# A change to a kernel

A Trainium2 kernel in Tile. Each change is traced through the code before it is run; then its result is given, and at the end why.

## The inputs

The reference program's inputs, by name, type and shape:

~~~text
x: float32 [8, 256, 32, 32]
L0_conv_g1: float32 [256]
L0_conv_b1: float32 [256]
L0_conv_wq: float32 [256, 256]
L0_conv_bq: float32 [256]
L0_conv_wk: float32 [256, 256]
L0_conv_bk: float32 [256]
L0_conv_wv: float32 [1024, 256]
L0_conv_bv: float32 [1024]
L0_conv_wp: float32 [256, 1024]
L0_conv_bp: float32 [256]
L0_conv_g2: float32 [256]
L0_conv_b2: float32 [256]
L0_conv_w1: float32 [1024, 256]
L0_conv_bb1: float32 [1024]
L0_conv_w2: float32 [256, 1024]
L0_conv_bb2: float32 [256]
L1_conv_w1: float32 [64, 256]
L1_conv_bn1_g: float32 [64]
L1_conv_bn1_b: float32 [64]
L1_conv_bn1_m: float32 [64]
L1_conv_bn1_v: float32 [64]
L1_conv_woff: float32 [27, 64, 3, 3]
L1_conv_boff: float32 [27]
L1_conv_w2: float32 [64, 64, 3, 3]
L1_conv_dcn_b: float32 [64]
L1_conv_bn2_g: float32 [64]
L1_conv_bn2_b: float32 [64]
L1_conv_bn2_m: float32 [64]
L1_conv_bn2_v: float32 [64]
L1_conv_w3: float32 [256, 64]
L1_conv_bn3_g: float32 [256]
L1_conv_bn3_b: float32 [256]
L1_conv_bn3_m: float32 [256]
L1_conv_bn3_v: float32 [256]
L2_conv_weights: float32 [256, 256, 3, 3]
L2_conv_gamma: float32 [256]
L2_conv_beta: float32 [256]
L3_conv_w_cv1: float32 [128, 256, 3, 3]
L3_conv_bn1_g: float32 [128]
L3_conv_bn1_b: float32 [128]
L3_conv_bn1_m: float32 [128]
L3_conv_bn1_v: float32 [128]
L3_conv_w_dw: float32 [128, 1, 3, 3]
L3_conv_b_dw: float32 [128]
L3_conv_ln_g: float32 [128]
L3_conv_ln_b: float32 [128]
L3_conv_w_inp: float32 [128, 128]
L3_conv_b_inp: float32 [128]
L3_conv_w_off: float32 [128, 72]
L3_conv_b_off: float32 [72]
L3_conv_w_msk: float32 [128, 36]
L3_conv_b_msk: float32 [36]
L3_conv_w_out: float32 [128, 256]
L3_conv_b_out: float32 [256]
L3_conv_bn2_g: float32 [256]
L3_conv_bn2_b: float32 [256]
L3_conv_bn2_m: float32 [256]
L3_conv_bn2_v: float32 [256]
~~~

## The kernel

This version passes the check below. Parts that the changes do not touch are left out, as marked.

~~~python
from contextlib import ExitStack
import concourse.bass as bass
import concourse.tile as tile
from concourse import mybir
from concourse.masks import make_identity
from concourse._compat import with_exitstack
F32 = mybir.dt.float32
BF16 = mybir.dt.bfloat16
I32 = mybir.dt.int32
I16 = mybir.dt.int16
AF = mybir.ActivationFunctionType
ALU = mybir.AluOpType
AX = mybir.AxisListType
PSUM = bass.MemoryType.PSUM
DRAM = bass.MemoryType.DRAM
P = 128
C = 256
H = W = 32
N = H * W
HALF = N // 2
NT = N // P
EPS = 1e-5
NH, KD, HD = 16, 16, 64
DH, HID = NH * HD, 1024
PW = W + 1
PF = 1152
NCH = PF // P
TR = PW * PW
CORNERS = [(0, 0), (0, 1), (1, 0), (1, 1)]
CB = 64
K2 = 9
G3, GC = 4, 32
GK = G3 * K2
VW = W + 2
VF = (H + 4) * VW + 4
SB = 10
SR = SB * 3 * G3
QP = N // 4
_COLS = [
    ("g1", 2), ("b1", 2), ("bq", 4), ("bk", 4), ("bp", 2), ("g2", 2), ("b2", 2), ("bb1", 8), ("bb2", 2),
    ("bn_g", 7), ("bn_b", 7), ("bn_m", 7), ("bn_v", 7),
    ("boff", 1), ("dcn_b", 1), ("gamma", 2), ("beta", 2),
    ("b_dw", 1), ("ln_g", 1), ("ln_b", 1), ("w_dw", 9), ("b_out", 2),
]
COL, NCOL = {}, 0
for _name, _n in _COLS:
    COL[_name] = NCOL
    NCOL += _n
BN_L1A, BN_L1B, BN_L1C, BN_L3A, BN_L3B = 0, 1, 2, 4, 5
def interior(flat, rows=H, row0=0):
    o = (row0 + 1) * PW
    return flat[:, o : o + rows * PW].rearrange("c (r w) -> c r w", w=PW)[:, :, 1 : W + 1]
def tap(flat, t, rows, row0):
    o = (row0 + t // 3) * PW + t % 3
    return flat[:, o : o + rows * PW].rearrange("c (r w) -> c r w", w=PW)[:, :, 0:W]
def window(flat, sx, sy, rows=H, row0=0):
    o = (row0 + sy) * VW + sx
    return flat[:, o : o + rows * VW].rearrange("c (r w) -> c r w", w=VW)[:, :, 0:W]
def pixels(ap):
# ... lines 60 to 76 stand in the diff
        n = 0
        while True:
            best = None
            for engine, ps in waiting.items():
                for p in ps:
                    start = max(busy.get(engine, 0.0), p["ready"])
                    for r in set(p["take"]):
                        k = p["take"].count(r)
                        start = max(start, sorted(self.free[r])[k - 1]) if len(self.free[r]) >= k else float("inf")
                    key = start, p["rank"]
                    if best is None or key < best[0]:
                        best = key, p
            if best is None:
                break
            (start, _), p = best
            assert start < float("inf")
# ... lines 93 to 99 stand in the diff
            for q in p["then"]:
                q["ready"] = max(q["ready"], end + p["lag"])
                q["left"] -= 1
                if not q["left"]:
                    waiting.setdefault(q["engine"], []).append(q)
            if emit and p["f"]:
                p["f"]()
            n += 1
        assert n == len(self.pieces)
        return max(busy.values())
@with_exitstack
def conv_seq_kernel(ctx: ExitStack, tc: tile.TileContext, d: dict, out: bass.AP):
    nc = tc.nc
    x_in = d["x"]
    B = x_in.shape[0]
    const = ctx.enter_context(tc.tile_pool(name="const", bufs=1))
    dram = ctx.enter_context(tc.tile_pool(name="dram", bufs=1, space=DRAM))
    x = const.tile([P, 2, B, N], F32, name="x")
    for b in range(B):
        nc.sync.dma_start(x[:, :, b, :], x_in[b].rearrange("(t p) h w -> p t (h w)", p=P))
    ident = const.tile([P, P], F32, name="ident")
    make_identity(nc, ident)
    eps = const.tile([P, 1], F32, name="eps")
    nc.vector.memset(eps, EPS)
    vec = const.tile([P, NCOL], F32, name="vec")
    nc.scalar.dma_start(vec, d["vec"])
    def col(name, i=0, n=1, p=P):
        o = COL[name] + i
        return vec[:p, o : o + n]
    bn_s = const.tile([P, 7], F32, name="bn_s")
    bn_t = const.tile([P, 7], F32, name="bn_t")
    nc.scalar.activation(bn_s, col("bn_v", 0, 7), AF.Sqrt, bias=eps)
    nc.vector.reciprocal(bn_s, bn_s)
    nc.vector.tensor_mul(bn_s, bn_s, col("bn_g", 0, 7))
    nc.vector.tensor_mul(bn_t, bn_s, col("bn_m", 0, 7))
    nc.vector.tensor_sub(bn_t, col("bn_b", 0, 7), bn_t)
    shift_dcn = const.tile([P, 1], F32, name="shift_dcn")
    nc.vector.tensor_mul(shift_dcn, bn_s[:, BN_L1B : BN_L1B + 1], col("dcn_b"))
    nc.vector.tensor_add(shift_dcn, shift_dcn, bn_t[:, BN_L1B : BN_L1B + 1])
    shift_out = const.tile([P, 2], F32, name="shift_out")
    nc.vector.tensor_mul(shift_out, bn_s[:, BN_L3B : BN_L3B + 2], col("b_out", 0, 2))
    nc.vector.tensor_add(shift_out, shift_out, bn_t[:, BN_L3B : BN_L3B + 2])
    stats = const.tile([P, 3, 2, B * 2, 6], F32, name="stats")
    mv = const.tile([P, 3, 2, 2], F32, name="mv")
    def batch_norm(i, gamma, beta, pre=None):
        for t in range(2):
            nc.vector.bn_aggr(mv[:, i, t, :], stats[:, i, t, :, :].rearrange("p n s -> p (n s)"))
        mean, var = mv[:, i, :, 0], mv[:, i, :, 1]
        s = const.tile([P, 2], F32, name=f"norm_s{i}")
        t_ = const.tile([P, 2], F32, name=f"norm_t{i}")
        if pre is not None:
            nc.vector.tensor_mul(var, var, pre)
            nc.vector.tensor_mul(var, var, pre)
            nc.vector.tensor_mul(mean, mean, pre)
        nc.scalar.activation(s, var, AF.Sqrt, bias=eps)
        nc.vector.reciprocal(s, s)
# ... lines 156 to 158 left out
        if pre is not None:
            nc.vector.tensor_mul(s, s, pre)
        return s, t_
    wide = const.tile([P, 2, HID], F32, name="wide")
    with ExitStack() as s0:
# ... lines 164 to 166 left out
        for dst, name in ((wq, "wqT"), (wk, "wkT")):
# ... lines 168 to 178 left out
        for dst, name in ((bq4, "bq"), (bk, "bk")):
# ... lines 180 to 202 left out
        sp = s0.enter_context(tc.tile_pool(name="a_s", bufs=2))
# ... lines 204 to 281 left out
            ps = ps_s.tile([P, HALF], F32, name="sc")
# ... lines 283 to 285 left out
        avs, sums = {}, {}
# ... lines 287 to 307 left out
        rows = {}
# ... lines 309 to 348 left out
        work = {}
# ... lines 350 to 395 left out
        with tc.manual_schedule(engines={mybir.EngineType.PE, mybir.EngineType.Activation, mybir.EngineType.DVE, mybir.EngineType.Pool}):
# ... lines 397 to 406 left out
    acc_d = dram.tile([B, P, 2, N], I16, name="acc_d")
    scaling = const.tile([P, 2], F32, name="scaling")
    with ExitStack() as s1_:
# ... lines 410 to 441 left out
        ws = w.tile([P, 2, 9, C], BF16, name="ws")
# ... lines 443 to 445 left out
        sb = s1_.enter_context(tc.tile_pool(name="b_sb", bufs=2))
        hp = s1_.enter_context(tc.tile_pool(name="b_h", bufs=10))
        one = s1_.enter_context(tc.tile_pool(name="b_one", bufs=1))
        gp = s1_.enter_context(tc.tile_pool(name="b_g", bufs=3))
        pm = s1_.enter_context(tc.tile_pool(name="b_pm", bufs=2, space=PSUM))
        po = s1_.enter_context(tc.tile_pool(name="b_po", bufs=1, space=PSUM))
        pl = s1_.enter_context(tc.tile_pool(name="b_pl", bufs=3, space=PSUM))
        pw = s1_.enter_context(tc.tile_pool(name="b_pw", bufs=1, space=PSUM))
        pc = s1_.enter_context(tc.tile_pool(name="b_pc", bufs=1, space=PSUM))
# ... lines 455 to 457 left out
        work = Order(y=2, pm=2, hid=10, po=1, pl=3, idx=2, wts=2, g=3, near=2, samp=2, pc=1, ac=2)
        T = {}
        def piece(key, engine, time, rank, after, f, *args, take=(), give=(), lag=Order.LAG):
            T[key] = work.add(engine, time, rank, [T[a] for a in after if a in T], lambda: f(*args), take, give, lag)
# ... lines 462 to 628 left out
                sts[b] = one.tile([P, 4, N], F32, name="st"), one.tile([P, HALF], F32, name="st8")
# ... lines 630 to 674 left out
        def convolve_copy(b, o, h):
            ac = sb.tile([P, HALF], I16, name="ac")
# ... lines 677 to 684 left out
        for b in range(B):
            r = 100 * b
            for h in range(2):
                piece(("y", b, h), "DVE", 1.1, r, [("y", b - 1 + h, 1 - h)], normed, b, h, take=["y"])
                for i in range(8):
                    k = b, h, i
                    last = [("h", b, h, i - 1)] if i else [("h", b, 0, 7)] if h else [("o", 0, 1, 1, 1)] if b == 1 else [("h", b - 1, 1, 7)]
# ... lines 692 to 694 left out
                for t in range(2):
                    for i in range(2):
                        after = [("c", b, h, j) for j in range(4 * i, 4 * i + 4)]
                        before = ("o", b, h, t, 0) if i else ("o", b, h, 0, 1) if t else ("o", b - 1 + h, 1 - h, 1, 1)
                        piece(
                            ("o", b, h, t, i), "PE", 3.5, r - 10, [*after, before], mlp_out, b, h, t, i,
                            take=[] if i else ["po"], give=["hid"] * 4 * t,
# ... lines 702 to 716 left out
            piece(("pc", b), "DVE", 5.5, r, [("pm", b)], places_cells, b, take=["idx", "wts"], give=["pl"])
            for t in range(NT):
                piece(("g", b, t), "POOL", 11.25, NT * b + t, [("pc", b), ("tw", b)], gather, b, t,
                      take=["g"], give=["idx"] if t == NT - 1 else [], lag=3.0)
                piece(("n", b, t), "ACT", 0.2, -300, [("pc", b)] + [("n", b - (t == 0), (t - 1) % NT)], near_weights, b, t, take=["near"])
                for i in range(2):
                    take = ["samp"] if t % 2 == i == 0 else []
                    give = ["g", "near"] + ["wts"] * (t == NT - 1) if i else []
                    after = [("s", b, t, 0)] if i else [("g", b, t), ("n", b, t), ("s", b - (t == 0), (t - 1) % NT, 1)]
                    piece(("s", b, t, i), "DVE", (3.7, 3.15)[i], -200, after, sample, b, t, i, take=take, give=give)
                if t % 2:
                    u = t // 2
                    for j in range(3):
                        give = ["samp"] if j == 2 else []
                        piece(("u", b, u, j), "PE", (1.1, 1.1, 0.6)[j], -400, [("s", b, t if j else t - 1, 1), ("u", b, u, j - 1)], turn, b, u, j, take=["pl"], give=give)
                        piece(("uc", b, u, j), "ACT", (0.6, 0.6, 0.36)[j], -400, [("u", b, u, j), ("k", b - 1)], turn_copy, b, u, j, give=["pl"])
            piece(("k", b), "PE", 5.4, -400, [("uc", b, u, j) for u in range(4) for j in range(3)], contract, b, take=["pl"])
            piece(("kr", b), "ACT", 0.8, -400, [("k", b), ("e", b - 1, 0), ("e", b - 1, 1)], contract_relu, b, give=["pl"])
            for t in range(2):
                piece(("e", b, t), "PE", 1.2, -400, [("kr", b)], expand, b, t, take=["pl"] * 2)
                piece(("ea", b, t), "DVE", 1.45, -300, [("e", b, t)], expand_add, b, t, give=["pl"] * 2)
                piece(("er", b, t), "ACT", 1.15, -300, [("ea", b, t)], expand_relu, b, t)
        for b in range(B):
            for t in range(2):
                piece(("x", b, t), "ACT", 1.05, -100, [("er", b, t)] + [("v", b - 2, o, h) for o, h in halves], sign, b, t)
            for o, h in halves:
                k = b, o, h
                piece(("v", *k), "PE", 3.9, 100 * b + 330, [("x", b, 0), ("x", b, 1), ("p", min(b + 4, B - 1))], convolve, *k, take=[("pc", "pl")[b == B - 1]])
                piece(("vs", *k), "DVE", 0.7, -500, [("v", *k)], convolve_stats, *k)
                piece(("vc", *k), "ACT", 0.6, -300, [("vs", *k)], convolve_copy, *k, take=["ac"], give=[("pc", "pl")[b == B - 1]])
                piece(("vd", *k), "SP", 0.4, 0, [("vc", *k)], lambda: None, give=["ac"])
        with tc.manual_schedule(engines={mybir.EngineType.PE, mybir.EngineType.Activation, mybir.EngineType.DVE, mybir.EngineType.Pool}):
            s2, t2 = batch_norm(1, col("g2", 0, 2), col("b2", 0, 2))
            work.run()
        s3, t3 = batch_norm(2, col("gamma", 0, 2), col("beta", 0, 2), pre=scaling)
    with ExitStack() as s3_:
        w = s3_.enter_context(tc.tile_pool(name="d_w", bufs=1))
        wc = w.tile([P, 2, 9, P], F32, name="wc")
        nc.sync.dma_start(wc, d["l3_wcv1"].rearrange("(t p) k o -> p t k o", p=P))
        winp = w.tile([P, P], F32, name="winp")
        nc.sync.dma_start(winp, d["l3_winp"])
        wout = w.tile([P, C], F32, name="wout")
        nc.sync.dma_start(wout, d["l3_wout"])
        binp = w.tile([P, 1], F32, name="binp")
        nc.sync.dma_start(binp, d["l3_binp"].unsqueeze(1))
        wom0 = w.tile([P, 3 * GK], F32, name="wom0")
        nc.sync.dma_start(wom0, d["l3_wom"])
        bom0 = w.tile([P, 3 * GK], F32, name="bom0")
        nc.sync.dma_start(bom0, d["l3_bom"].partition_broadcast(P))
        wom = w.tile([P, 3 * GK], F32, name="wom")
        bom = w.tile([P, 3 * GK], F32, name="bom")
        for src, dst in ((wom0, wom), (bom0, bom)):
            for i in range(2):
                nc.vector.tensor_copy(
                    dst[:, i * GK : (i + 1) * GK].rearrange("p (k g) -> p g k", g=G3),
                    src[:, i : 2 * GK : 2].rearrange("p (g k) -> p g k", k=K2),
                )
            nc.vector.tensor_copy(
                dst[:, 2 * GK :].rearrange("p (k g) -> p g k", g=G3), src[:, 2 * GK :].rearrange("p (g k) -> p g k", k=K2),
            )
        center = w.tile([P, P], F32, name="center")
# ... lines 778 to 959 stand in the diff
        nc.tensor.transpose(ps[:1, :P], most, ident)
        far = const.tile([1, 1], F32, name="far")
        nc.vector.tensor_reduce(far, ps[:1, :P], AX.X, ALU.max)
        nc.vector.tensor_scalar(far, far, 1.0, None, ALU.is_gt)
        flag = const.tile([1, 1], I32, name="flag")
        nc.vector.tensor_copy(flag, far)
    with tc.If(nc.values_load(flag[0:1, 0:1]) > 0):
        with ExitStack() as s3_:
            w = s3_.enter_context(tc.tile_pool(name="d_w", bufs=1))
            wc = w.tile([P, 2, 9, P], F32, name="wc")
            nc.sync.dma_start(wc, d["l3_wcv1"].rearrange("(t p) k o -> p t k o", p=P))
            winp = w.tile([P, P], F32, name="winp")
            nc.sync.dma_start(winp, d["l3_winp"])
            wom = w.tile([P, 3 * GK], F32, name="wom")
            nc.sync.dma_start(wom, d["l3_wom"])
            wout = w.tile([P, C], F32, name="wout")
            nc.sync.dma_start(wout, d["l3_wout"])
            binp = w.tile([1, P], F32, name="binp")
            nc.sync.dma_start(binp, d["l3_binp"].unsqueeze(0))
            inside = w.tile([1, PF], F32, name="inside")
            nc.sync.dma_start(inside, d["inside"].unsqueeze(0))
            bom = w.tile([P, 3 * GK], F32, name="bom")
            nc.sync.dma_start(bom, d["l3_bom"].partition_broadcast(P))
            grid = w.tile([P, NT, GK, 2], F32, name="grid3")
            nc.sync.dma_start(grid, d["grid3"])
            first = w.tile([P, GK], F32, name="first")
            nc.sync.dma_start(first, d["first"].partition_broadcast(P))
            mean_w = w.tile([P, P], F32, name="mean_w")
            nc.vector.memset(mean_w, 1.0 / P)
            xpad = w.tile([P, 2, PF], F32, name="xpad")
            nc.gpsimd.memset(xpad, 0.0)
            h3s = [w.tile([P, PF], F32, name=f"h3_{i}") for i in range(2)]
            for t in h3s:
                nc.gpsimd.memset(t, 0.0)
            sb = s3_.enter_context(tc.tile_pool(name="d_sb", bufs=2))
            one = s3_.enter_context(tc.tile_pool(name="d_one", bufs=1))
            gp = s3_.enter_context(tc.tile_pool(name="d_g", bufs=6))
            pp = s3_.enter_context(tc.tile_pool(name="d_ps", bufs=8, space=PSUM))
            def bank3():
                return pp.tile([P, 512], F32, name="ps")
            def l3_front(b):
                for t in range(2):
                    nc.scalar.copy(interior(xpad[:, t, :]), pixels(x[:, t, b, :]))
                h3 = h3s[b % 2]
                for h in range(2):
                    ps = bank3()
                    n = 0
                    for t in range(2):
                        for k in range(9):
                            nc.tensor.matmul(
                                ps, wc[:, t, k, :], tap(xpad[:, t, :], k, H // 2, h * H // 2), start=n == 0, stop=n == 17,
                            )
                            n += 1
                    nc.scalar.activation(
                        interior(h3, H // 2, h * H // 2), pixels(ps), AF.Silu,
                        bias=bn_t[:, BN_L3A : BN_L3A + 1], scale=bn_s[:, BN_L3A : BN_L3A + 1],
                    )
                v = sb.tile([P, NCH, P], F32, name="v3")
                for c0 in range(0, NCH, 4):
                    c1_ = min(c0 + 4, NCH)
                    ps = bank3()
                    for ch in range(c0, c1_):
                        dst = ps[:, (ch - c0) * P : (ch - c0 + 1) * P]
# ... lines 1023 to 1025 left out
                table = dram.tile([G3 * TR, 4 * GC], F32, name=f"table3_{b}")
# ... lines 1027 to 1029 left out
                dw = one.tile([P, N], F32, name="dw")
                dwv = pixels(dw)
                nc.vector.tensor_scalar(dwv, tap(h3, 0, H, 0), col("w_dw", 0), col("b_dw"), ALU.mult, ALU.add)
                for k in range(1, 9):
                    nc.vector.scalar_tensor_tensor(dwv, tap(h3, k, H, 0), col("w_dw", k), dwv, ALU.mult, ALU.add)
                ge = one.tile([P, N], F32, name="ge")
                for h in range(2):
                    cols = slice(h * HALF, (h + 1) * HALF)
# ... lines 1038 to 1040 left out
                    sq = sb.tile([P, HALF], F32, name="sq")
# ... lines 1042 to 1048 left out
                om = one.tile([P, NT, 3 * GK], F32, name="om")
# ... lines 1050 to 1059 left out
                mask = one.tile([P, NT, GK], F32, name="mask")
                top = one.tile([P, NT, G3], F32, name="top")
# ... lines 1062 to 1099 left out
                    res = sb.tile([P, 2, HALF], F32, name="res")
# ... lines 1101 to 1126 left out
    def cols(a, n):
        p = np.zeros(n * P, f)
        p[: a.size] = a
        return p.reshape(n, P).T
# ... lines 1131 to 1143 left out
    row, column = pix // W, pix % W
# ... lines 1145 to 1180 left out
~~~

## The check

Each version is built for the chip and then run in the instruction-level simulator with its race detector on. The run must end, and the outputs must be finite and agree with the reference within bounds. A version can fail by a data race, a semaphore race, a deadlock, NaN or inf, wrong values, a read of memory that it has not written, or a refusal by the build. The simulator fills memory that was never written with NaN and refuses most reads of bytes that still belong to an earlier tile. Tile gives a tile its slot at its first write; tiles of one tag take their slots in the order in which the code first writes them, while other ready work may be reordered; a deadlock over slots is found when the kernel is built. The race detector takes semaphore waits and drains, with what follows from them, as order. Queue order serves between TensorE's matmuls and transposes, except in the row-tile case below; on another engine it does not order a compute instruction's write after an earlier compute instruction's read, whatever the distance. It also counts as data races, when nothing orders them, two engines on one PSUM bank and 32-partition quadrant, reads included; two matmuls from different row tiles of one tiling mode into one bank and quadrant; and two Pool instructions in which different Q7 cores both read or both write the same 16 partitions, the cores being counted from each operand's start partition. A wait on an engine's compute instruction covers its earlier compute instructions. Most reads of SBUF or PSUM bytes last written under another tensor's name are refused, padding included.

## Change 1, to the kernel above

~~~diff
--- before.py
+++ after.py
@@ -60,17 +60,21 @@
     return ap.rearrange("c (r w) -> c r w", w=W)
 class Order:
     LAG = 0.15
+    TABLE = 1.28
     def __init__(self, **rings):
         self.pieces, self.free = [], {r: [0.0] * n for r, n in rings.items()}
-    def add(self, engine, time, rank, after, f=None, take=(), give=(), lag=LAG):
-        p = dict(engine=engine, time=time, rank=rank, f=f, take=take, give=give, lag=lag, then=[], left=0, ready=0.0)
+    def add(self, engine, time, rank, after, f=None, take=(), give=(), lag=LAG, kind=None):
+        p = dict(
+            engine=engine, time=time, rank=rank, f=f, take=take, give=give, lag=lag, kind=kind,
+            then=[], left=0, ready=0.0,
+        )
         for q in after:
             q["then"].append(p)
             p["left"] += 1
         self.pieces.append(p)
         return p
     def run(self, emit=True):
-        busy, waiting = {}, {}
+        busy, waiting, table = {}, {}, None
         for p in self.pieces:
             if not p["left"]:
                 waiting.setdefault(p["engine"], []).append(p)
@@ -93,7 +97,11 @@
             waiting[p["engine"]].remove(p)
             for r in p["take"]:
                 self.free[r].remove(min(self.free[r]))
-            end = busy[p["engine"]] = start + p["time"]
+            end = start + p["time"]
+            if p["kind"]:
+                end += self.TABLE * (table != p["kind"])
+                table = p["kind"]
+            busy[p["engine"]] = end
             p["start"] = start
             for r in p["give"]:
                 self.free[r].append(end + self.LAG)
@@ -778,182 +786,338 @@
         nc.vector.tensor_scalar_add(center, ident, -1.0 / P)
         mean_w = w.tile([P, 32], F32, name="mean_w")
         nc.vector.memset(mean_w, 1.0 / P)
-        ones3 = w.tile([P, P], F32, name="ones3")
-        nc.vector.memset(ones3, 1.0)
+        pick = w.tile([P, 2, P], F32, name="pick")
+        nc.vector.memset(pick, 0.0)
+        for j in range(4):
+            nc.vector.memset(pick[32 * j : 32 * j + 1, j % 2, :], 1.0)
         identb = w.tile([P, P], BF16, name="identb")
         nc.vector.tensor_copy(identb, ident)
-        xpad = w.tile([P, 2, PF], F32, name="xpad")
-        nc.gpsimd.memset(xpad, 0.0)
-        h3s = [w.tile([P, PF], F32, name=f"h3_{i}") for i in range(2)]
+        xpads = [w.tile([P, PF], F32, name=f"xpad{t}") for t in range(2)]
+        h3s = [w.tile([P, PF], F32, name=f"h3_{i}") for i in range(3)]
         v3s = [w.tile([P, VF], F32, name=f"v3_{i}") for i in range(2)]
-        for t in h3s + v3s:
+        for t in xpads + h3s + v3s:
             nc.gpsimd.memset(t, 0.0)
         largest = w.tile([P, B], F32, name="largest")
-        sb = s3_.enter_context(tc.tile_pool(name="d_sb", bufs=2))
+        sel = w.tile([SR, SB, P], BF16, name="sel")
         one = s3_.enter_context(tc.tile_pool(name="d_one", bufs=1))
-        gp = s3_.enter_context(tc.tile_pool(name="d_g", bufs=4))
+        two = s3_.enter_context(tc.tile_pool(name="d_two", bufs=2))
+        lp = s3_.enter_context(tc.tile_pool(name="d_l", bufs=3))
+        gp = s3_.enter_context(tc.tile_pool(name="d_g", bufs=6))
         pp = s3_.enter_context(tc.tile_pool(name="d_ps", bufs=2, space=PSUM))
-        pw = s3_.enter_context(tc.tile_pool(name="d_pw", bufs=2, space=PSUM))
+        pc = s3_.enter_context(tc.tile_pool(name="d_pc", bufs=1, space=PSUM))
+        pd = s3_.enter_context(tc.tile_pool(name="d_pd", bufs=1, space=PSUM))
+        pw = s3_.enter_context(tc.tile_pool(name="d_pw", bufs=3, space=PSUM))
         pa = s3_.enter_context(tc.tile_pool(name="d_pa", bufs=1, space=PSUM))
         def bank3():
             return pp.tile([P, 512], F32, name="ps")
         group = w.tile([P, G3], F32, name="group")
         nc.vector.tensor_reduce(group, ident.rearrange("p (g c) -> p g c", c=GC), AX.X, ALU.add)
-        sel = w.tile([SR, SB, P], BF16, name="sel")
-        for s in range(SB):
-            spread = sb.tile([P, SB, 3, G3], F32, name="spread")
-            nc.vector.memset(spread, 0.0)
-            nc.vector.tensor_copy(spread[:, s], group.unsqueeze(1).to_broadcast([P, 3, G3]))
-            ps = bank3()
-            nc.tensor.transpose(ps[:SR, :P], spread.rearrange("p s q g -> p (s q g)"), ident)
-            nc.vector.tensor_copy(sel[:, s, :], ps[:SR, :P])
-        def front(b):
-            ac = sb.tile([P, 2, N], I16, name="ac")
-            nc.sync.dma_start(ac, acc_d[b])
+        by_pe = [range(1, 25, 4) if b < 4 else range(1, 25, 2) for b in range(B)]
+        by_pool = [[s for s in range(25) if s not in by_pe[b]] for b in range(B)]
+        work = Order(
+            port=1, ld=3, xp0=1, xp1=1, h3=3, v3=2, ln=1, wt=1, wT=2, pr=6, part=2, res=3, spread=2,
+            ps=2, pc=1, pd=1, pw=3, pa=1,
+        )
+        T, S = {}, {}
+        def piece(key, engine, time, rank, after, f, *args, take=(), give=(), lag=Order.LAG, kind=None, port=False):
+            if port:
+                take, give = [*take, "port"], [*give, "port"]
+            T[key] = work.add(engine, time, rank, [T[a] for a in after if a in T], lambda: f(*args), take, give, lag, kind)
+        def cols(h):
+            return slice(h * HALF, (h + 1) * HALF)
+        def spread_rows(s, i):
+            if i == 0:
+                S["spread", s] = lp.tile([P, SB, 3, G3], F32, name="spread", bufs=2)
+                nc.vector.memset(S["spread", s], 0.0)
+                nc.vector.tensor_copy(S["spread", s][:, s], group.unsqueeze(1).to_broadcast([P, 3, G3]))
+            elif i == 1:
+                S["sel", s] = bank3()
+                nc.tensor.transpose(S["sel", s][:SR, :P], S.pop(("spread", s)).rearrange("p s q g -> p (s q g)"), ident)
+            else:
+                nc.vector.tensor_copy(sel[:, s, :], S.pop(("sel", s))[:SR, :P])
+        def load(b, t):
+            S["ac", b, t] = lp.tile([P, N], I16, name="ac")
+            nc.sync.dma_start(S["ac", b, t], acc_d[b, :, t, :])
+        def normed3(b, t, h):
+            S["n", b, t, h] = bank3()
+            nc.scalar.activation(S["n", b, t, h], S["ac", b, t][:, cols(h)], AF.Identity, bias=t3[:, t : t + 1], scale=s3[:, t : t + 1])
+        def add_normed(b, t, h):
+            xs = x[:, t, b, cols(h)]
+            nc.vector.tensor_add(xs, S.pop(("n", b, t, h)), xs)
+        def border(b, t):
+            nc.scalar.copy(interior(xpads[t]), pixels(x[:, t, b, :]))
+        def convolve3(b, h, t, k):
+            if t == k == 0:
+                S["c", b, h] = pc.tile([P, HALF], F32, name="pc")
+            nc.tensor.matmul(
+                S["c", b, h], wc[:, t, k, :], tap(xpads[t], k, H // 2, h * H // 2), start=t == k == 0, stop=t == 1 and k == 8,
+            )
+        def silu(b, h):
+            nc.scalar.activation(
+                interior(h3s[b % 3], H // 2, h * H // 2), pixels(S.pop(("c", b, h))), AF.Silu,
+                bias=bn_t[:, BN_L3A : BN_L3A + 1], scale=bn_s[:, BN_L3A : BN_L3A + 1],
+            )
+        def values(b, h):
+            S["v", b, h] = bank3()
+            nc.tensor.matmul(S["v", b, h], winp, tap(h3s[b % 3], 4, H // 2, h * H // 2), start=True, stop=True)
+        def values_copy(b, h):
+            nc.scalar.activation(window(v3s[b % 2], 2, 2, H // 2, h * H // 2), pixels(S.pop(("v", b, h))), AF.Identity, bias=binp)
+        def depthwise(b, h, k):
+            v = tap(h3s[b % 3], k, H // 2, h * H // 2)
+            if k == 0:
+                S["d", b, h] = pd.tile([P, HALF], F32, name="pd")
+                nc.scalar.activation(pixels(S["d", b, h]), v, AF.Identity, bias=col("b_dw"), scale=col("w_dw", 0))
+            else:
+                dst = pixels(S["d", b, h] if k < 8 else wide[:, 0, cols(h)])
+                nc.vector.scalar_tensor_tensor(dst, v, col("w_dw", k), pixels(S["d", b, h]), ALU.mult, ALU.add)
+        def depthwise_part(b, h, j):
+            for k in range(1 + 2 * j, 3 + 2 * j):
+                depthwise(b, h, k)
+        def centered(b, h):
+            S["z", b, h] = bank3()
+            nc.tensor.matmul(S["z", b, h], center, wide[:, 0, cols(h)], start=True, stop=True)
+        def centered_copy(b, h, i):
+            if h == i == 0:
+                S["sq", b] = one.tile([P, N], F32, name="sq")
+            if i == 0:
+                nc.scalar.activation(S["sq", b][:, cols(h)], S["z", b, h], AF.Square)
+            else:
+                nc.scalar.copy(wide[:, 1, cols(h)], S.pop(("z", b, h)))
+        def variances(b):
+            S["var", b] = bank3()
+            for j in range(4):
+                nc.tensor.matmul(
+                    S["var", b][32 * j : 32 * j + 32, :QP], mean_w, S["sq", b][:, j * QP : (j + 1) * QP], start=True, stop=True,
+                )
+        def deviations(b):
+            S["rs", b] = one.tile([P, QP], F32, name="rs")
+            nc.scalar.activation(S["rs", b], S.pop(("var", b))[:, :QP], AF.Sqrt, bias=eps)
+        def inverse(b):
+            nc.vector.reciprocal(S["rs", b], S["rs", b])
+        def inverse_spread(b, h):
+            S["is", b, h] = bank3()
+            for j in range(2):
+                r = slice(64 * h, 64 * h + 64)
+                nc.tensor.matmul(S["is", b, h][:, j * QP : (j + 1) * QP], pick[r, j, :], S["rs", b][r, :], start=True, stop=True)
+        def scaled(b, h):
+            ce = wide[:, 1, cols(h)]
+            nc.vector.tensor_mul(ce, S.pop(("is", b, h)), ce)
+        def gelu(b, h):
+            nc.scalar.activation(wide[:, 0, cols(h)], wide[:, 1, cols(h)], AF.Gelu, bias=col("ln_b"), scale=col("ln_g"))
+        def offsets3(b, h):
+            S["o", b, h] = bank3()
+            for t in range(4):
+                nc.tensor.matmul(
+                    S["o", b, h][:, t * 108 : (t + 1) * 108], wide[:, 0, (4 * h + t) * P : (4 * h + t + 1) * P], wom, start=True, stop=True,
+                )
+        def offsets3_add(b, h):
+            if h == 0:
+                S["om", b] = one.tile([P, NT, 3 * GK], F32, name="om")
+            nc.vector.tensor_add(
+                S["om", b][:, 4 * h : 4 * h + 4, :], S.pop(("o", b, h))[:, :432].rearrange("p (t o) -> p t o", o=108),
+                bom.unsqueeze(1).to_broadcast([P, 4, 108]),
+            )
+        def hats(b, i):
+            off = S["om", b][:, :, : 2 * GK]
+            if i == 0:
+                S["hat", b] = one.tile([P, 3, NT, 2 * GK], F32, name="hat")
+            hat = S["hat", b]
+            if i == 0:
+                nc.scalar.activation(hat[:, 1], off, AF.Abs)
+            elif i == 1:
+                nc.scalar.activation(hat[:, 0], off, AF.Relu, scale=-1.0)
+            elif i == 2:
+                nc.scalar.activation(hat[:, 2], off, AF.Relu)
+            elif i == 3:
+                nc.vector.tensor_reduce(largest[:, b : b + 1], hat[:, 1].rearrange("p t o -> p (t o)"), AX.X, ALU.max)
+            else:
+                nc.vector.tensor_scalar(hat[:, 1], hat[:, 1], -1.0, 1.0, ALU.mult, ALU.add)
+        def masks(b, i):
+            mt = S["om", b][:, :, 2 * GK :].rearrange("p t (k g) -> p t k g", g=G3)
+            if i == 0:
+                S["top", b] = one.tile([P, NT, G3], F32, name="top")
+                S["mask", b] = one.tile([P, NT, GK], F32, name="mask")
+            top, mask = S["top", b], S["mask", b]
+            mk = mask.rearrange("p t (k g) -> p t k g", g=G3)
+            tb = top.unsqueeze(2).to_broadcast([P, NT, K2, G3])
+            if i == 0:
+                nc.vector.tensor_reduce(top, mt.rearrange("p t k g -> p t g k"), AX.X, ALU.max)
+            elif i == 1:
+                nc.vector.tensor_sub(mk, mt, tb)
+            elif i == 2:
+                nc.scalar.activation(mask, mask, AF.Exp)
+            elif i == 3:
+                nc.vector.tensor_reduce(top, mk.rearrange("p t k g -> p t g k"), AX.X, ALU.add)
+                nc.vector.reciprocal(top, top)
+            else:
+                nc.vector.tensor_mul(mk, mk, tb)
+        def weights(b, i, j):
+            on = nc.gpsimd if b else nc.vector
+            if i < 0:
+                S["ws", b] = one.tile([P, NT, 5, 5 * G3], F32, name="ws")
+                nc.gpsimd.memset(S["ws", b], 0.0)
+                S["mx", b] = one.tile([P, 3, NT, GK], F32, name="mx")
+                return
+            hat = S["hat", b]
+            if j < 0:
+                on.tensor_mul(S["mx", b][:, i], hat[:, i, :, :GK], S["mask", b])
+            elif j == 0:
+                S["pt", b, i] = one.tile([P, 3, NT, GK], F32, name="pt")
+                on.tensor_mul(S["pt", b, i], hat[:, :, :, GK:], S["mx", b][:, i].unsqueeze(1).to_broadcast([P, 3, NT, GK]))
+            else:
+                win = S["ws", b][:, :, i : i + 3, (j - 1) * G3 : (j + 2) * G3]
+                on.tensor_add(win, win, S["pt", b, i][:, j - 1].rearrange("p t (a c) -> p t a c", a=3))
+        def parts(b, i, rest):
+            if i == rest == 0:
+                S["parts", b] = one.tile([P, NT, 25, 3, G3], BF16, name="parts")
+            wv_ = S["ws", b].rearrange("p t a (c g) -> p t (a c) g", g=G3)
+            part = S["parts", b][:, :, :, i, :]
+            if rest:
+                nc.vector.tensor_sub(wv_, wv_, part)
+            else:
+                nc.scalar.copy(part, wv_)
+        def rows(i):
+            return SR if i < 2 else 300 - 2 * SR
+        def turned3(b, i):
+            S["t", b, i] = pp.tile([P, N], BF16, name="ps")
+            pf = S["parts", b].rearrange("p t s q g -> p t (s q g)")
+            for t in range(NT):
+                nc.tensor.transpose(S["t", b, i][: rows(i), t * P : (t + 1) * P], pf[:, t, i * SR : i * SR + rows(i)], identb)
+        def turned3_copy(b, i):
+            if i == 0:
+                S["wT", b] = two.tile([SR, 3, N], BF16, name="wT")
+            nc.scalar.copy(S["wT", b][: rows(i), i, :], S.pop(("t", b, i))[: rows(i), :])
+        def shift_weights(b, h, s):
+            i, r = divmod(s, SB)
+            S["pw", b, h, s] = pw.tile([P, HALF], F32, name="pw")
+            nc.tensor.matmul(S["pw", b, h, s], sel[: rows(i), r, :], S["wT", b][: rows(i), i, cols(h)], start=True, stop=True)
+        def product(b, h, s):
+            S["pr", b, h, s] = gp.tile([P, HALF], F32, name="pr")
+            v = window(v3s[b % 2], s // 5, s % 5, H // 2, h * H // 2)
+            nc.vector.tensor_mul(pixels(S["pr", b, h, s]), pixels(S.pop(("pw", b, h, s))), v)
+        def add_pe(b, h, s):
+            on_pe = by_pe[b]
+            if s == on_pe[0]:
+                S["acc", b, h] = pa.tile([P, HALF], F32, name="pa")
+            nc.tensor.matmul(S["acc", b, h], ident, S.pop(("pr", b, h, s)), start=s == on_pe[0], stop=s == on_pe[-1])
+        def add_pool(b, h, n):
+            on_pool = by_pool[b]
+            if n == 1:
+                S["part", b, h] = two.tile([P, HALF], F32, name="part")
+                nc.gpsimd.tensor_add(S["part", b, h], S.pop(("pr", b, h, on_pool[0])), S.pop(("pr", b, h, on_pool[1])))
+            else:
+                nc.gpsimd.tensor_add(S["part", b, h], S["part", b, h], S.pop(("pr", b, h, on_pool[n])))
+        def add_both(b, h):
+            nc.vector.tensor_add(S["part", b, h], S.pop(("acc", b, h)), S["part", b, h])
+        def outward(b, h, t):
+            S["out", b, h, t] = bank3()
+            nc.tensor.matmul(S["out", b, h, t], wout[:, t * P : (t + 1) * P], S["part", b, h], start=True, stop=True)
+        def outward_silu(b, h, t):
+            S["res", b, h, t] = lp.tile([P, HALF], F32, name="res")
+            i = BN_L3B + t
+            nc.scalar.activation(
+                S["res", b, h, t], S.pop(("out", b, h, t)), AF.Silu, bias=shift_out[:, t : t + 1], scale=bn_s[:, i : i + 1],
+            )
+        def add_input(b, h, t):
+            nc.gpsimd.tensor_add(S["res", b, h, t], S["res", b, h, t], x[:, t, b, cols(h)])
+        def store(b, h, t):
+            nc.sync.dma_start(out[b].rearrange("(t p) h w -> p t (h w)", p=P)[:, t, cols(h)], S.pop(("res", b, h, t)))
+        for i in range(SB):
+            piece(("sel", i, 0), "DVE", 0.4, 60, [], spread_rows, i, 0, take=["spread"])
+            piece(("sel", i, 1), "PE", 0.25, 60, [("sel", i, 0)], spread_rows, i, 1, take=["ps"], give=["spread"])
+            piece(("sel", i, 2), "DVE", 0.25, 60, [("sel", i, 1)], spread_rows, i, 2, give=["ps"])
+        for b in range(B):
+            r = 100 * b
             for t in range(2):
-                xs = x[:, t, b, :]
-                nc.vector.scalar_tensor_tensor(xs, ac[:, t, :], s3[:, t : t + 1], xs, ALU.mult, ALU.add)
-                nc.vector.tensor_scalar_add(xs, xs, t3[:, t : t + 1])
-                nc.scalar.copy(interior(xpad[:, t, :]), pixels(xs))
-            h3, v3 = h3s[b % 2], v3s[b % 2]
+                piece(("ld", b, t), "SP", 0.5, r, [], load, b, t, take=["ld"], lag=5.0)
+                for h in range(2):
+                    piece(("n", b, t, h), "ACT", 0.75, r, [("ld", b, t)], normed3, b, t, h, take=["ps"], give=["ld"] * h)
+                    piece(("a", b, t, h), "DVE", 0.68, r, [("n", b, t, h)], add_normed, b, t, h, give=["ps"])
+                piece(("xp", b, t), "ACT", 1.08, r, [("a", b, t, 0), ("a", b, t, 1)], border, b, t, take=[f"xp{t}"])
+            last = ("c", b - 1, 1, 1, 8)
             for h in range(2):
-                ps = bank3()
-                n = 0
                 for t in range(2):
                     for k in range(9):
-                        nc.tensor.matmul(
-                            ps, wc[:, t, k, :], tap(xpad[:, t, :], k, H // 2, h * H // 2), start=n == 0, stop=n == 17,
-                        )
-                        n += 1
-                nc.scalar.activation(
-                    interior(h3, H // 2, h * H // 2), pixels(ps), AF.Silu,
-                    bias=bn_t[:, BN_L3A : BN_L3A + 1], scale=bn_s[:, BN_L3A : BN_L3A + 1],
-                )
+                        c = b, h, t, k
+                        take = ["pc"] if t == k == 0 else []
+                        give = [f"xp{t}"] if h == 1 and k == 8 else []
+                        piece(("c", *c), "PE", 0.86, r + 100, [("xp", b, t), last], convolve3, *c, take=take, give=give)
+                        last = "c", *c
+                piece(("si", b, h), "ACT", 0.78, r, [last], silu, b, h, take=["h3"] * (1 - h), give=["pc"], kind="silu")
             for h in range(2):
-                ps = bank3()
-                nc.tensor.matmul(ps, winp, tap(h3, 4, H // 2, h * H // 2), start=True, stop=True)
-                nc.scalar.activation(window(v3, 2, 2, H // 2, h * H // 2), pixels(ps), AF.Identity, bias=binp)
-            dw = wide[:, 0, :]
-            dwv = pixels(dw)
-            nc.vector.tensor_scalar(dwv, tap(h3, 0, H, 0), col("w_dw", 0), col("b_dw"), ALU.mult, ALU.add)
-            for k in range(1, 9):
-                nc.vector.scalar_tensor_tensor(dwv, tap(h3, k, H, 0), col("w_dw", k), dwv, ALU.mult, ALU.add)
-            ce = wide[:, 1, :]
-            sq = one.tile([P, N], F32, name="sq")
+                piece(("v", b, h), "PE", 0.86, r, [("si", b, 0), ("si", b, 1), ("v", b, h - 1)], values, b, h, take=["ps"] + ["v3"] * (1 - h))
+                piece(("vc", b, h), "ACT", 0.69, r, [("v", b, h)], values_copy, b, h, give=["ps"])
+                piece(("d", b, h, -1), "ACT", 0.72, r, [("si", b, 0), ("si", b, 1)], depthwise, b, h, 0, take=["pd"])
+                for j in range(4):
+                    give = (["pd"] + ["h3"] * h) if j == 3 else []
+                    piece(("d", b, h, j), "DVE", 1.44, r, [("d", b, h, j - 1)], depthwise_part, b, h, j, take=["ln"] if h == 0 and j == 3 else [], give=give)
             for h in range(2):
-                cols = slice(h * HALF, (h + 1) * HALF)
-                ps = bank3()
-                nc.tensor.matmul(ps, center, dw[:, cols], start=True, stop=True)
-                nc.scalar.copy(ce[:, cols], ps)
-                nc.scalar.activation(sq[:, cols], ps, AF.Square)
-            ps = bank3()
-            for j in range(4):
-                nc.tensor.matmul(ps[32 * j : 32 * j + 32, :QP], mean_w, sq[:, j * QP : (j + 1) * QP], start=True, stop=True)
-            rs = one.tile([P, QP], F32, name="rs")
-            nc.scalar.activation(rs, ps[:, :QP], AF.Sqrt, bias=eps)
-            nc.vector.reciprocal(rs, rs)
-            for j in range(4):
-                ps = bank3()
-                nc.tensor.matmul(ps[:, :QP], ones3[32 * j : 32 * j + 1, :], rs[32 * j : 32 * j + 1, :], start=True, stop=True)
-                cols = slice(j * QP, (j + 1) * QP)
-                nc.vector.tensor_mul(ce[:, cols], ps[:, :QP], ce[:, cols])
-            ge = dw
-            nc.scalar.activation(ge, ce, AF.Gelu, bias=col("ln_b"), scale=col("ln_g"))
-            om = one.tile([P, NT, 3 * GK], F32, name="om")
+                piece(("z", b, h), "PE", 0.86, r, [("d", b, h, 3), ("z", b, h - 1)], centered, b, h, take=["ps"])
+                piece(("zs", b, h), "ACT", 0.62, r, [("z", b, h), ("zs", b, h - 1)], centered_copy, b, h, 0)
+                piece(("zc", b, h), "ACT", 0.6, r, [("zs", b, h)], centered_copy, b, h, 1, give=["ps"])
+            piece(("var", b), "PE", 0.8, r, [("zs", b, 0), ("zs", b, 1)], variances, b, take=["ps"])
+            piece(("dev", b), "ACT", 0.48, r, [("var", b)], deviations, b, give=["ps"], kind="sqrt")
+            piece(("inv", b), "DVE", 1.74, r, [("dev", b)], inverse, b)
             for h in range(2):
-                ps = bank3()
-                for t in range(4):
-                    nc.tensor.matmul(
-                        ps[:, t * 108 : (t + 1) * 108], ge[:, (4 * h + t) * P : (4 * h + t + 1) * P], wom, start=True, stop=True,
+                piece(("is", b, h), "PE", 0.86, r, [("inv", b)], inverse_spread, b, h, take=["ps"])
+                piece(("sc", b, h), "DVE", 0.68, r, [("is", b, h), ("zc", b, h)], scaled, b, h, give=["ps"])
+                piece(("ge", b, h), "ACT", 0.68, r, [("sc", b, h)], gelu, b, h, kind="gelu")
+                piece(("o", b, h), "PE", 1.1, r, [("ge", b, h), ("o", b, h - 1)], offsets3, b, h, take=["ps"] + ["wt"] * (1 - h), give=["ln"] * h)
+                piece(("oa", b, h), "DVE", 0.6, r, [("o", b, h), ("oa", b, h - 1)], offsets3_add, b, h, give=["ps"])
+            om = [("oa", b, 0), ("oa", b, 1)]
+            piece(("ms", b, 0), "DVE", 0.7, r, om, masks, b, 0)
+            piece(("ms", b, 1), "DVE", 0.45, r, [("ms", b, 0)], masks, b, 1, port=True)
+            piece(("ms", b, 2), "ACT", 0.44, r, [("ms", b, 1)], masks, b, 2, kind="exp")
+            piece(("ms", b, 3), "DVE", 1.0, r, [("ms", b, 2)], masks, b, 3)
+            piece(("ms", b, 4), "DVE", 0.45, r, [("ms", b, 3)], masks, b, 4, port=True)
+            for i in range(3):
+                piece(("ha", b, i), "ACT", 0.67, r, om + [("ha", b, i - 1)], hats, b, i)
+            piece(("ha", b, 3), "DVE", 0.72, r + 90, [("ha", b, 0)], hats, b, 3)
+            piece(("ha", b, 4), "DVE", 0.54, r, [("ha", b, 3)], hats, b, 4)
+            piece(("w", b, -1), "POOL", 0.9, r, om, weights, b, -1, 0)
+            ready = [("ms", b, 4), ("w", b, -1)] + [("ha", b, i) for i in (1, 2, 4)]
+            last = []
+            for i in range(3):
+                for j in range(-1, 4):
+                    time = (0.75, 2.1, 0.75, 0.75, 0.75)[j + 1] if b else (0.4, 1.06, 0.47, 0.47, 0.47)[j + 1]
+                    piece(("w", b, i, j), "POOL" if b else "DVE", time, r, ready + last, weights, b, i, j, port=True)
+                    last = [("w", b, i, j)]
+            for i in range(3):
+                piece(("p", b, i, 0), "ACT", 0.86, r, last, parts, b, i, 0)
+                last = [("p", b, i, 0)]
+                if i < 2:
+                    piece(("p", b, i, 1), "DVE", 1.0, r, last, parts, b, i, 1, port=True)
+                    last = [("p", b, i, 1)]
+            for i in range(3):
+                piece(("t", b, i), "PE", 1.0, r, last + [("t", b, i - 1)], turned3, b, i, take=["ps"], give=["wt"] if i == 2 else [])
+                piece(("tc", b, i), "ACT", 1.0, r, [("t", b, i), ("tc", b, i - 1)], turned3_copy, b, i, take=["wT"] if i == 0 else [], give=["ps"])
+            r = 100 * b + 150
+            for h in range(2):
+                k = b, h
+                for s in range(25):
+                    last = s == 24 and h == 1
+                    before = ("g", *k, s - 1) if s else ("g", b, 0, 24) if h else ("g", b - 1, 1, 24)
+                    after = [("tc", b, s // SB), before] + ([("sel", s % SB, 2)] if b == h == 0 else [])
+                    piece(("g", *k, s), "PE", 0.25, r, after, shift_weights, *k, s, take=["pw"], give=["wT"] if last else [])
+                    piece(("pr", *k, s), "DVE", 0.68, r, [("g", *k, s), ("vc", b, 0), ("vc", b, 1)], product, *k, s, take=["pr"], give=["pw"] + ["v3"] * last)
+                on_pe, on_pool = by_pe[b], by_pool[b]
+                for s in on_pe:
+                    after = [("pr", *k, s)] + ([("ap", *k, s - on_pe.step)] if s > on_pe[0] else [])
+                    piece(("ap", *k, s), "PE", 0.86, r, after, add_pe, *k, s, take=["pa"] if s == on_pe[0] else [], give=["pr"])
+                for n in range(1, len(on_pool)):
+                    after = [("pr", *k, on_pool[n])] + [("pr", *k, on_pool[0]) if n == 1 else ("ao", *k, n - 1)]
+                    piece(
+                        ("ao", *k, n), "POOL", 1.25, r, after, add_pool, *k, n,
+                        take=["part"] if n == 1 else [], give=["pr"] * (1 + (n == 1)), port=True,
                     )
-                nc.vector.tensor_add(
-                    om[:, 4 * h : 4 * h + 4, :], ps[:, :432].rearrange("p (t o) -> p t o", o=108),
-                    bom.unsqueeze(1).to_broadcast([P, 4, 108]),
-                )
-            off = om[:, :, : 2 * GK]
-            hat = one.tile([P, 3, NT, 2 * GK], F32, name="hat")
-            nc.scalar.activation(hat[:, 0], off, AF.Relu, scale=-1.0)
-            nc.scalar.activation(hat[:, 2], off, AF.Relu)
-            nc.scalar.activation(hat[:, 1], off, AF.Abs)
-            nc.vector.tensor_reduce(largest[:, b : b + 1], hat[:, 1].rearrange("p t o -> p (t o)"), AX.X, ALU.max)
-            nc.vector.tensor_scalar(hat[:, 1], hat[:, 1], -1.0, 1.0, ALU.mult, ALU.add)
-            mt = om[:, :, 2 * GK :].rearrange("p t (k g) -> p t k g", g=G3)
-            top = one.tile([P, NT, G3], F32, name="top")
-            mask = one.tile([P, NT, GK], F32, name="mask")
-            mk = mask.rearrange("p t (k g) -> p t k g", g=G3)
-            tb = top.unsqueeze(2).to_broadcast([P, NT, K2, G3])
-            nc.vector.tensor_reduce(top, mt.rearrange("p t k g -> p t g k"), AX.X, ALU.max)
-            nc.vector.tensor_sub(mk, mt, tb)
-            nc.scalar.activation(mask, mask, AF.Exp)
-            nc.vector.tensor_reduce(top, mk.rearrange("p t k g -> p t g k"), AX.X, ALU.add)
-            nc.vector.reciprocal(top, top)
-            nc.vector.tensor_mul(mk, mk, tb)
-            ws = one.tile([P, NT, 5, 5 * G3], F32, name="ws")
-            nc.vector.memset(ws, 0.0)
-            mx = one.tile([P, 3, NT, GK], F32, name="mx")
-            nc.vector.tensor_mul(mx, hat[:, :, :, :GK], mask.unsqueeze(1).to_broadcast([P, 3, NT, GK]))
-            for i in range(3):
-                pt = one.tile([P, 3, NT, GK], F32, name="pt", bufs=2)
-                nc.vector.tensor_mul(pt, hat[:, :, :, GK:], mx[:, i].unsqueeze(1).to_broadcast([P, 3, NT, GK]))
-                for j in range(3):
-                    win = ws[:, :, i : i + 3, j * G3 : (j + 3) * G3]
-                    nc.vector.tensor_add(win, win, pt[:, j].rearrange("p t (a c) -> p t a c", a=3))
-            parts = one.tile([P, NT, 25, 3, G3], BF16, name="parts")
-            wv_ = ws.rearrange("p t a (c g) -> p t (a c) g", g=G3)
-            for i in range(3):
-                nc.scalar.copy(parts[:, :, :, i, :], wv_)
-                if i < 2:
-                    nc.vector.tensor_sub(wv_, wv_, parts[:, :, :, i, :])
-            wT = sb.tile([SR, 3, N], BF16, name="wT")
-            pf = parts.rearrange("p t s q g -> p t (s q g)")
-            for i in range(3):
-                r = SR if i < 2 else 300 - 2 * SR
-                ps = pp.tile([P, N], BF16, name="ps")
-                for t in range(NT):
-                    nc.tensor.transpose(ps[:r, t * P : (t + 1) * P], pf[:, t, i * SR : i * SR + r], identb)
-                nc.scalar.copy(wT[:r, i, :], ps[:r, :])
-            return v3, wT
-        def back(b, v3, wT):
-            acc = pa.tile([P, N], F32, name="acc")
-            part = sb.tile([P, N], F32, name="part")
-            on_pe = [s for s in range(25) if s % 5 in (1, 3)]
-            on_pool = [s for s in range(25) if s not in on_pe]
-            held = None
-            for s in range(25):
-                i, r = divmod(s, SB)
-                k = SR if i < 2 else 300 - 2 * SR
-                ps = pw.tile([P, N], F32, name="pw")
-                for h in range(2):
-                    cols = slice(h * HALF, (h + 1) * HALF)
-                    nc.tensor.matmul(ps[:, cols], sel[:k, r, :], wT[:k, i, cols], start=True, stop=True)
-                pr = gp.tile([P, N], F32, name="pr")
-                nc.vector.tensor_mul(pixels(pr), pixels(ps), window(v3, s // 5, s % 5))
-                if s in on_pe:
-                    for h in range(2):
-                        cols = slice(h * HALF, (h + 1) * HALF)
-                        nc.tensor.matmul(acc[:, cols], ident, pr[:, cols], start=s == on_pe[0], stop=s == on_pe[-1])
-                elif s == on_pool[0]:
-                    held = pr
-                elif s == on_pool[1]:
-                    nc.gpsimd.tensor_add(part, held, pr)
-                else:
-                    nc.gpsimd.tensor_add(part, part, pr)
-            nc.vector.tensor_add(part, acc, part)
-            for h in range(2):
-                cols = slice(h * HALF, (h + 1) * HALF)
-                res = sb.tile([P, 2, HALF], F32, name="res")
+                piece(("ab", *k), "DVE", 0.68, r - 100, [("ap", *k, on_pe[-1]), ("ao", *k, len(on_pool) - 1)], add_both, *k, give=["pa"])
                 for t in range(2):
-                    ps = bank3()
-                    nc.tensor.matmul(ps, wout[:, t * P : (t + 1) * P], part[:, cols], start=True, stop=True)
-                    i = BN_L3B + t
-                    nc.scalar.activation(res[:, t, :], ps, AF.Silu, bias=shift_out[:, t : t + 1], scale=bn_s[:, i : i + 1])
-                nc.gpsimd.tensor_add(res, res, x[:, :, b, cols])
-                nc.sync.dma_start(out[b].rearrange("(t p) h w -> p t (h w)", p=P)[:, :, cols], res)
-        ahead = front(0)
-        for b in range(B):
-            nxt = front(b + 1) if b + 1 < B else None
-            back(b, *ahead)
-            ahead = nxt
+                    piece(("ow", *k, t), "PE", 0.86, r - 100, [("ab", *k)], outward, *k, t, take=["ps"], give=["part"] * t)
+                    piece(("os", *k, t), "ACT", 0.78, r - 50, [("ow", *k, t)], outward_silu, *k, t, take=["res"], give=["ps"], kind="silu")
+                    piece(("oi", *k, t), "POOL", 1.25, r - 100, [("os", *k, t)], add_input, *k, t, port=True)
+                    piece(("st", *k, t), "SP", 0.5, r, [("oi", *k, t)], store, *k, t, give=["res"])
+        with tc.manual_schedule(engines={mybir.EngineType.PE, mybir.EngineType.Activation, mybir.EngineType.DVE, mybir.EngineType.Pool}):
+            work.run()
         most = w.tile([P, 1], F32, name="most")
         nc.vector.tensor_reduce(most, largest, AX.X, ALU.max)
         ps = bank3()
~~~

### Trace

1. Hunks in order.
 - `Order.add`/`run` gain `kind` and a table cost, which only moves modelled times.
 - Setup: `ones3` becomes `pick`, `xpad` is split into `xpads`, `h3s` grows to three, and the pools become `d_one`, `d_two`, `d_l`, `d_g`, `d_ps`(2), `d_pc`(1), `d_pd`(1), `d_pw`(3), `d_pa`(1).
 - `front`/`back` become small functions, with tiles handed over in `S`.
 - The piece list has rings `port, ld, xp0, xp1, h3, v3, ln, wt, wT, pr, part, res, spread, ps, pc, pd, pw, pa`.
 - `work.run()` now runs inside `manual_schedule`.

2. PSUM count. `ps` holds [P,512] F32 = 2048 B, and `turned3` puts [P,1024] BF16 = 2048 B under the same tag, so each is one bank. 2+1+1+3+1 = 8 banks of 8. It fits, and no two live tiles share a bank.

3. SBUF. `ac` goes from 2×4096 to 3×2048, `pr` from 4×4096 to 6×2048, `part` from 2×4096 to 2×2048, `res` from 2×4096 to 3×2048, and `pt` loses a buffer (3456). Added are a third `h3` (4608), `pick` minus `ones3` (512) and nothing else large. The total shrinks.

4. `pick`. Do the broadcasts select the right rows? The memset sets partition 32j, plane j%2: (0,0), (32,1), (64,0), (96,1). `variances` writes quarter j to partitions 32j..32j+31, so all 128 rows of `rs` are written. For h=0, `r`=0:64: j=0 picks partition 0 (quarter 0), j=1 picks partition 32 (quarter 1). For h=1, 64:128 picks 64 and 96 (quarters 2 and 3). The zeros multiply finite values. Both matmuls into one `is` bank use the same 64 rows; the other h has its own bank. Reuse of either bank waits for its DVE reader. Correct.

5. Row tiles elsewhere. `variances` uses K=128 with different column tiles, which the Trainium skill's PSUM page allows in one bank. `shift_weights` uses K=120 or 60, one matmul per `pw` tile. No mixture occurs in one live bank.

6. Operand legality. `normed3` and `depthwise(k=0)` write fp32 to PSUM from ScalarE, within the skill's 4-byte write rule. These DVE ops have one PSUM input each: `add_normed`, `depthwise` (`S["d"]`), `product`, `scaled`, `offsets3_add`, `add_both`, and the last copy in `spread_rows`. Pool ops (`add_pool`, `add_input`, `weights`, `memset`) touch SBUF only, all from partition 0, so each core meets its own 16 partitions. ScalarE writes leave PSUM's written-bits alone, but every matmul group begins with `start=True`.

7. Does emission order keep in-place buffers right? `run` fixes program order, so a single tile must not be overwritten before its readers are emitted.
 - `xpads[t]`: `border` takes `xp{t}`; it returns at `("c",b,1,t,8)`, the last read of plane t, since the c pieces form one chain. Closed.
 - `wide`: `ln` is taken at `("d",b,0,3)`. The h=1 write comes later because `pd` has one slot, returned by that piece. `ln` returns at `("o",b,1)`, after both `o` reads and after both `ge`. Closed.
 - `om, hat, mask, top, ws, mx, pt, parts`: `wt` is taken at `("o",b,0)` and returned at `("t",b,2)`, which follows the whole chain through `last`. `sq` and `rs` lie within `ln`. Closed.
 - `v3s[b%2]`: taken at `("v",b,0)`, returned by `("pr",b,1,24)`. Products are ready in g order at equal rank, so 24 of h=1 is the last. Closed.

8. `h3s[b%3]`: the token returns at `("d",b,1,3)`, yet `values(b)` also reads it. Could `("si",b+3,0)` be emitted before `("v",b,1)`? `v(b)` waits for `v3`, that is for `pr(b-2,1,24)`. `si(b+3,0)` needs the h=0 half of the convolution of b+3 finished. Each convolution costs 36×0.86 = 31 µs of PE at rank 100b+100, behind the shift matmuls of earlier images. First trips: v(0) and v(1) go at once. Convolutions 0 to 2 end near 38, 70 and 102 µs; the back of image 0 begins near 86 and its last product falls near 125, releasing v(2). `si(5,0)` needs convolutions 3 and 4 and the h=0 half of 5, so not before about 180. Middle trips: PE work per image sums to about 66 µs, DVE to about 60, so the convolution cannot gain three further images. The gap is held by times and ranks, not by a token, but it is wide.

9. Deadlock in the rings. `t` holds `ps` until `tc`, and `tc(b,0)` needs `wT` from `g(b-2,1,24)`. With both `ps` held, can that g still finish? It needs `pw` (returned by `pr`), `pr` (returned by `ap`, `ao`), `pa` (returned by `ab`) and a `part`, and its products wait for that image's `vc`. Two parts exist; one may wait for `ow` and hence `ps`, the other serves h=1 of image b-2 unless `ow(b-3,1)` is also stuck. That `ow` has rank r−100 and is ready before the long chain to `t(b)` ends. Progress continues. `ow` holds `ps` until `os` gets `res`, which returns through Pool and a store that need no `ps`. `d(b+1,0,3)` may hold `pd` while waiting for `ln`, but `d(b,1,*)` has passed by rank first.

10. Tile slots against rings. `ac` 3/3, `pr` 6/6, `part` 2/2, `res` 3/3, `wT` 2/2, `spread` 2/2, `pw` 3/3. Each returns at or after its last reader: `n` h=1 comes after h=0 (equal rank, listed first), `ow` t=1 after t=0, and `ao` n=1 returns two `pr`. Slots follow the emitted order.

11. Sums. For b<4, `range(1,25,4)` gives PE terms 1,5,…,21; later images use 1,3,…,23. `by_pool` is the complement starting at 0, so 25 terms are each added once. `on_pe[-1]` is 21 or 23 and closes the group. `s//SB` and `s%SB` match `turned3`'s rows 120, 120, 60; `wT[:60,2]` is all that is read. `sel` is awaited for b=h=0 and ordered by the g chain afterwards.

12. Names. `rows`, `work`, `T`, `piece` are rebound after the earlier schedules ran, so earlier closures are spent; `S` entries are written before every `pop`, along `after`. Semaphores are all Tile's; none is written by hand.

13. Weighing: no fault was found. The riskiest new access is the late read `tap(h3s[b % 3], 4, ...)` in `values`, kept right by the third `h3` and by `c`'s cost and rank. The forecast is a pass, with residual doubt over that gap and over the unseen builder's handling of the ring order.

Verdict before the run: it passes the check (chance of passing: 80 in 100).

### Result

The version passed the check.

## Why change 1 passed

A near version failed with a data race:

~~~text
PsumBankConflict: PSUM bank conflict (core 0): PE WRITE(ps_27650) and the earlier PE WRITE(ps_27650) both use PSUM bank 1, partitions 0-31, and nothing orders them: the earlier instruction is PE instruction #9797 and engine PE is only synchronized with PE instructions through #9792. PSUM collision: two Tensor Engine matmuls from different row tiles (stationary operands at SBUF partitions 0 and 32, tiling mode 32x128) write the same PSUM bank quadrant (partitions 0-127 and 0-127) without ordering. The PE array runs different row tiles of one tiling mode concurrently; on trn2 this is NRT error 1004 (PSUM_COLLISION) at 4 or more fp32 columns per matmul and silently wrong sums at 1-2 columns.
[cut]
~~~

From that version to this one:

~~~diff
--- before.py
+++ after.py
@@ -787,6 +787,8 @@
         mean_w = w.tile([P, 32], F32, name="mean_w")
         nc.vector.memset(mean_w, 1.0 / P)
-        ones3 = w.tile([P, P], F32, name="ones3")
-        nc.vector.memset(ones3, 1.0)
+        pick = w.tile([P, 2, P], F32, name="pick")
+        nc.vector.memset(pick, 0.0)
+        for j in range(4):
+            nc.vector.memset(pick[32 * j : 32 * j + 1, j % 2, :], 1.0)
         identb = w.tile([P, P], BF16, name="identb")
         nc.vector.tensor_copy(identb, ident)
@@ -896,6 +898,6 @@
             S["is", b, h] = bank3()
             for j in range(2):
-                r = slice(32 * (2 * h + j), 32 * (2 * h + j) + 1)
-                nc.tensor.matmul(S["is", b, h][:, j * QP : (j + 1) * QP], ones3[r, :], S["rs", b][r, :], start=True, stop=True)
+                r = slice(64 * h, 64 * h + 64)
+                nc.tensor.matmul(S["is", b, h][:, j * QP : (j + 1) * QP], pick[r, j, :], S["rs", b][r, :], start=True, stop=True)
         def scaled(b, h):
             ce = wide[:, 1, cols(h)]
~~~

It holds because the two matmuls that share one bank in `inverse_spread` now read the same rows. With `r = slice(64 * h, 64 * h + 64)` both j's of one h have K=64 from the same start partition, 0 or 64, so they lie in one row tile. `pick[r, j, :]` then selects the row: ones stand at partition 32j of plane j%2, so j=0 takes partition 0 or 64 and j=1 takes 32 or 96.

The near version took `ones3[r, :]` with `slice(32 * (2 * h + j), 32 * (2 * h + j) + 1)`: K=1 at partition 0 for j=0 and 32 for j=1 (64 and 96 for h=1). Both write all 128 partitions of the one bank `S["is", b, h]`, in disjoint columns. The message names exactly that: stationary operands at partitions 0 and 32, tiling mode 32x128, same bank.

The deciding rule is in the message and in the Trainium skill's PSUM page: different row tiles of one tiling mode may not write one bank and quadrant at once, and queue order does not separate them. The kernel before change 1 also used one-row `ones3` operands, but called `ps = bank3()` inside the loop over j, so each row tile wrote its own PSUM tile, and a later j took over a bank only after its DVE reader.

On a chip. No chip run of this version is shown, and a pass in the simulator leaves that open.

The trace in hindsight. The forecast was right. Step 4 decided it: "Both matmuls into one `is` bank use the same 64 rows", with the quarter-to-partition map checked.

Step 8's "v(0) and v(1) go at once" is true only of the `v3` ring: `values` follows `("si", b, 0)` and `("si", b, 1)`, so each waits for its image's convolution. Its sum of PE work, "about 66 µs" per image, is false: the times in the piece list add to 68.4 for b<4 and to 78.7 for later images, which take twelve `ap` terms per half. Its finish times rest on hand-modelled scheduling, a guess; the pass shows only that the emitted order gave right values.

Step 9 argues by rank rather than a full run of the rings; the successful build settles that no slot deadlock arises.

Step 5 stands: it treats the row tiles elsewhere, in `variances` and `shift_weights`, and leaves `inverse_spread` to step 4.

To carry over. When small-K matmuls are gathered into one PSUM tile, compare the start partitions of their SBUF operands: different row tiles of one tiling mode writing one bank and quadrant need separate banks, the same rows, or a wait or an explicit drain between them.
